# A change to a kernel

A Trainium2 kernel in raw Bass. Each change is traced through the code before it is run; then its result is given, and at the end why.

## The inputs

From the reference program:

~~~python
kernel_name = 'mk_rec_standalone_d1_rec_r8_16dac0'
~~~

The reference program's inputs, by name, type and shape:

~~~text
r_keys: float32 [512, 1024, 64]
r_queries: float32 [512, 64]
L0_rec_W_att: float32 [64, 64]
L0_rec_gru_Wx: float32 [64, 192]
L0_rec_gru_Wh: float32 [64, 192]
L0_rec_gru_b_in: float32 [192]
L0_rec_gru_b_rec: float32 [192]
L0_rec_agru_Wx: float32 [64, 128]
L0_rec_agru_Wh: float32 [64, 128]
L0_rec_agru_b: float32 [128]
~~~

## The kernel

This version passes the check below. Parts that the changes do not touch are left out, as marked.

~~~python
from contextlib import ExitStack
import concourse.bass as bass
from concourse import mybir
F32 = mybir.dt.float32
BF16 = mybir.dt.bfloat16
ALU = mybir.AluOpType
ACT = mybir.ActivationFunctionType
AX_X = mybir.AxisListType.X
P = 128
CHUNK = 4
BODY = 2 * CHUNK
def recurrent_attention_kernel(nc, keys_t, queries_t, weight_columns, bias_columns, agru_b_row, out):
    n_chunks, _, chunk_cols = keys_t.shape
    U = weight_columns.shape[0]
    COLS = chunk_cols // CHUNK
    T = n_chunks * CHUNK
    GC = COLS // 2
    GROUPS = (0, 1)
    HALVES = P // U
    TM = T // P
    BM = HALVES * COLS // P
    assert HALVES == 2 and GC == P and T % BODY == 0
    BODIES = T // BODY
    ROW0 = BODY
    PAIRS = 32 // BODY
    outs_dram = nc.dram_tensor("gru_outputs", (BODIES, 2, P, CHUNK, COLS), F32).ap()
    logits_dram = nc.dram_tensor("logits", (T + ROW0, HALVES, COLS), F32).ap()
    attn_dram = nc.dram_tensor("attention", (HALVES, T, COLS), F32).ap()
# ... lines 29 to 31 left out
    with ExitStack() as ctx:
        def sb(name, shape, dtype=F32):
            return ctx.enter_context(nc.sbuf_tensor(name, shape, dtype))
        def bank(name):
            return ctx.enter_context(nc.psum_tensor(name, [P, 512], F32))
        def sem(name):
            return ctx.enter_context(nc.semaphore(name))
        def sems(name):
            return [sem(f"{name}_{'ab'[g]}") for g in GROUPS]
        PARTS = ((0, slice(0, GC // 2)), (1, slice(GC // 2, GC)))
        def part_sems(name):
            return [[sem(f"{name}_{'ab'[g]}{part}") for part, _ in PARTS] for g in GROUPS]
        def parity_sems(name):
            return [[sem(f"{name}_{'ab'[g]}_{('even', 'odd')[parity]}") for parity in range(2)] for g in GROUPS]
        weights = sb("weights", [P, 11, U])
        GX_Z, GX_R, GX_H, GH_Z, GH_R, GH_H, AX_R, AX_C, AH_R, AH_C, ATT = range(11)
        BIASES = 6
        B_R, B_Z, B_RH, B_XH, B_AR, B_AC = range(BIASES)
# ... lines 50 to 71 left out
        attn = sb("attn", [P, 2, CHUNK, COLS])
        attn_rest = sb("attn_rest", [P, 2, COLS])
        a_new = sb("a_new", [P, 2, COLS])
        a_kept = sb("a_kept", [P, 2, COLS])
        state = sb("state", [P, 2, COLS])
        r_bank = [bank(f"r_bank_{'ab'[g]}") for g in GROUPS]
        z_bank = [bank(f"z_bank_{'ab'[g]}") for g in GROUPS]
        c_bank = [bank(f"c_bank_{'ab'[g]}") for g in GROUPS]
# ... lines 80 to 85 left out
        x_loaded = [sem("x_loaded_0"), sem("x_loaded_1")]
        x_used = sem("x_used")
        h_ready, r_summed, rh_summed, z_summed = sems("h_ready"), sems("r_summed"), sems("rh_summed"), sems("z_summed")
        xr_summed, xz_summed, xh_summed = sems("xr_summed"), sems("xz_summed"), sems("xh_summed")
        z_ready, zr_ready = sems("z_ready"), sems("z_rest_ready")
        gated_ready, cand_ready, new_ready = part_sems("gated_ready"), part_sems("cand_ready"), part_sems("new_ready")
# ... lines 92 to 100 left out
        a_loaded = [sem("a_loaded_0"), sem("a_loaded_1")]
        axr_summed, axc_summed, ar_summed, rc_summed = (
            sems(name) for name in ("axr_summed", "axc_summed", "ar_summed", "rc_summed"))
        rest_ready = sem("rest_ready")
        agated_ready, acand_ready = sems("agated_ready"), sems("acand_ready")
        r_ready, ar_ready, anew_ready = parity_sems("r_ready"), parity_sems("ar_ready"), parity_sems("anew_ready")
        s_ready, akept_ready = sems("s_ready"), sems("akept_ready")
        out_stored, table_loaded = sem("out_stored"), sem("table_loaded")
        FIRST, HALF = BODY + 1, BODY // 2
        def seen_by_pe(s, g):
            return s + 2 if g == 0 else (s + 1 if s else FIRST)
        def by_parity(s):
            return s % BODY // 2 + 1
        ANEW = [s // 2 + 1 + s % 2 for s in range(BODY)]
        def gcols(g):
            return slice(g * GC, (g + 1) * GC)
        def hid_part(g):
            return c_bank[g][:, 0:GC]
        def inp_part(g):
            return c_bank[g][:, GC:2 * GC]
        def lanes(half):
            return slice(half * U, (half + 1) * U)
        def h_at(s):
            s = s % BODY
            return h[:, s // CHUNK, s % CHUNK, :]
        def x_at(s):
            s = s % BODY
            return x[:, s // CHUNK, s % CHUNK, :]
        def attn_at(s):
            return attn[:, s // CHUNK, s % CHUNK, :]
        N_WEIGHT_DMAS = HALVES + 1
        N_TURN = TM * BM
        PER_COPY = 4
        N_COPY = N_TURN // PER_COPY
        assert TM == 2 * PER_COPY and BM == 4
        def turn_bank(n):
            return (r_bank + z_bank)[n % 4]
        block = ctx.enter_context(nc.Block())
        @block.sync
        def _(sp):
            def load_x(dram, k, b):
                for half in range(HALVES):
                    rows = lanes(half)
                    src = (dram[k, b, rows] if isinstance(k, int)
                           else dram[bass.ds(k, 1), b, rows].rearrange("a p s c -> (a p) s c"))
                    sp.dma_start(x[lanes(1 - half), b], src).then_inc(x_loaded[b], 16)
            def store_outs(k, b):
                for g in GROUPS:
                    if isinstance(k, int) and b == 1:
                        sp.wait_ge(h_last[g], 1)
                    else:
                        sp.wait_ge(z_summed[g], k * BODY + (CHUNK * (b + 1) + 2))
                dst = (outs_dram[k, b] if isinstance(k, int)
                       else outs_dram[bass.ds(k, 1), b].rearrange("a p s c -> (a p) s c"))
                sp.dma_start(dst, h[:, b]).then_inc(outs_stored[b], 16)
            def store_logits(k):
                sp.wait_ge(logits_copied, k * BODY + BODY)
                for half in range(HALVES):
                    dst = (logit_bodies[k, half] if isinstance(k, int)
                           else logit_bodies[bass.ds(k, 1), half].rearrange("a i c -> (a i) c"))
                    sp.dma_start(dst, logit_rows[half * U:half * U + BODY, :]).then_inc(logits_stored, 16)
            def load_attn(k, b):
                for half in range(HALVES):
                    src = (attn_bodies[k, b, half].rearrange("(a s) c -> a s c", a=1) if isinstance(k, int)
                           else attn_bodies[bass.ds(k, 1), b, half])
                    sp.dma_start(attn[lanes(half), b],
                                 src.broadcast_to((U, CHUNK, COLS))).then_inc(a_loaded[b], 16)
            with nc.allow_non_contiguous_dma("biases of one column each"):
                sp.dma_start(bias_raw[:], bias_columns.rearrange("(a u) n -> a n u", a=1)).then_inc(bias_raw_loaded, 16)
# ... lines 170 to 183 left out
            with sp.Fori(0, BODIES - 1) as k:
                for b in range(2):
                    sp.wait_ge(x_used, k * BODY + CHUNK * (b + 1))
                    load_x(keys, k + 1, b)
                    if b == 0:
                        store_logits(k)
                    store_outs(k, b)
            sp.wait_ge(x_loaded[0], 32 * BODIES)
            sp.sem_inc(x_loaded[0], 32)
            def load_rows(m0, m1, part):
                for half in range(HALVES):
                    sp.dma_start(time_rows[:, m0:m1, half * COLS:(half + 1) * COLS],
                                 logits_dram[ROW0 + m0 * P:ROW0 + m1 * P, half].rearrange("(m p) c -> p m c", p=P)
                                 ).then_inc(rows_loaded[part], 16)
            EARLY = (ROW0 + (TM - 1) * P) // BODY
# ... lines 199 to 203 left out
            store_logits(BODIES)
            sp.wait_ge(logits_stored, 32 * (BODIES + 2))
            load_rows(TM - 1, TM, 1)
            for b in range(2):
                sp.wait_ge(outs_stored[b], 16 * (BODIES + 1))
            sp.wait_ge(x_used, T)
            sp.wait_ge(x_last, 1)
            for b in range(2):
# ... lines 212 to 220 left out
                load_attn(0, b)
            sp.wait_ge(attn_stored[1], 16 * HALVES)
            with sp.Fori(0, BODIES - 1) as k:
                for b in range(2):
                    sp.wait_ge(x_used, k * BODY + (T + CHUNK * (b + 1)))
                    load_x(outs_dram, k + 1, b)
                    for g in GROUPS:
                        sp.wait_ge(s_ready[g], k * BODY + (CHUNK * (b + 1) + 1))
                    sp.wait_ge(rest_ready, k * BODY + (CHUNK * (b + 1) + 1))
                    load_attn(k + 1, b)
            for loaded, count in ((x_loaded[0], 2 * BODIES + 1), (a_loaded[0], BODIES)):
                sp.wait_ge(loaded, 32 * count)
                sp.sem_inc(loaded, 32)
            for g in GROUPS:
                sp.wait_ge(s_ready[g], T + 1)
            sp.dma_start(out, state[:, (T - 1) % 2, :]).then_inc(out_stored, 16)
            sp.wait_ge(out_stored, 16)
        @block.gpsimd
        def _(pool):
            nc.gpsimd.memset(ident[:], 0.0).then_inc(id_zeroed, 1)
            pool.wait_ge(id_zeroed, 1)
            nc.gpsimd.affine_select(out=ident[:], in_=ident[:], compare_op=ALU.not_equal, fill=1.0, base=0,
                                    pattern=[[-1, P]], channel_multiplier=1).then_inc(id_ready, 1)
            for g in GROUPS:
                pool.sem_inc(kept_ready[g], 1)
                pool.sem_inc(prod_ready[g], 1)
                nc.gpsimd.memset(a_kept[:, 1, gcols(g)], 0.0).then_inc(akept_ready[g], 1)
            pool.wait_ge(qw_ready, 1)
            def product(s, g):
                nc.gpsimd.tensor_tensor(prod[:, (s - 1) % BODY, gcols(g)], h_at(s - 1)[:, gcols(g)], qw[:, gcols(g)],
                                        ALU.mult).then_inc(prod_ready[g], 1)
            with pool.Fori(0, T, BODY) as t0:
                for s in range(BODY):
                    due = t0 + (s + 2)
                    if s % 4 == 0:
                        summed = t0 + (s + 5)
                    for g in GROUPS:
                        pool.wait_ge(z_ready[g], due)
                        nc.gpsimd.tensor_tensor(kept[:, g], z_gate[:, g], h_at(s - 1)[:, gcols(g)],
                                                ALU.mult).then_inc(kept_ready[g], 1)
                        if g == 0 and s % 4 == 0:
                            pool.wait_ge(logits_summed, summed)
                        product(s, g)
            for g in GROUPS:
                pool.wait_ge(h_last[g], 1)
                product(BODY, g)
            with pool.Fori(0, T, BODY) as t0:
                for s in range(BODY):
                    done, due = t0 + (s + 1), t0 + (s + 2)
                    for g in GROUPS:
                        pool.wait_ge(s_ready[g], done)
                        if g == 0:
                            pool.wait_ge(rest_ready, due)
                        nc.gpsimd.tensor_tensor(a_kept[:, s % 2, gcols(g)], attn_rest[:, s % 2, gcols(g)],
                                                state[:, (s - 1) % 2, gcols(g)], ALU.mult).then_inc(akept_ready[g], 1)
        @block.scalar
        def _(act):
            for g in GROUPS:
                act.sem_inc(z_ready[g], 1)
                act.sem_inc(zr_ready[g], FIRST)
            act.sem_inc(r_ready[1][1], HALF)
            act.sem_inc(ar_ready[1][1], HALF)
            act.sem_inc(rest_ready, 1)
            act.wait_ge(consts_ready, 3)
            nc.scalar.activation(r_gate[:, 0, 0:1], prod[:, BODY - 2, 0:1], ACT.Sigmoid).then_inc(table_loaded, 1)
            act.wait_ge(table_loaded, 1)
            def copy_logits(t0):
                act.wait_ge(logits_summed, t0 + (BODY + 2))
                act.wait_ge(logits_stored, t0 * PAIRS + 32)
                nc.scalar.activation(logit_rows[:], logit_bank[:, 0:COLS], ACT.Copy).then_inc(logits_copied, BODY)
            with act.Fori(0, T, BODY) as t0:
                for s in range(BODY):
                    if s == 2:
                        copy_logits(t0)
                    due = t0 + (s + 2)
                    for g in GROUPS:
                        act.wait_ge(r_summed[g], due)
                        nc.scalar.activation(r_gate[:, g], r_bank[g][:, 0:GC], ACT.Sigmoid).then_inc(r_ready[g][s % 2], 1)
                        act.wait_ge(z_summed[g], due)
                        nc.scalar.activation(z_gate[:, g], z_bank[g][:, 0:GC], ACT.Sigmoid).then_inc(z_ready[g], 1)
                        nc.scalar.activation(z_rest[:, g], z_bank[g][:, 0:GC], ACT.Sigmoid,
                                             scale=-1.0).then_inc(zr_ready[g], 1)
            copy_logits(T)
            for m in range(BM):
                act.wait_ge(stat_ready, m + 1)
                nc.scalar.activation(batch_rows[:, m], batch_rows[:, m], ACT.Exp, bias=softmax_stat[:, 1, m:m + 1],
                                     accum_out=softmax_stat[:, 2, m:m + 1]).then_inc(exp_ready, 1)
            nc.scalar.activation(r_gate[:, 0, 0:1], prod[:, BODY - 2, 0:1], ACT.Sigmoid).then_inc(table_loaded, 1)
            act.wait_ge(table_loaded, 2)
            for m in range(BM):
                act.wait_ge(back, 2 * m + 2)
                nc.scalar.activation(time_rows[:, PER_COPY:, m * P:(m + 1) * P],
                                     turn_bank(2 * m + 1)[:].rearrange("p (k c) -> p k c", k=PER_COPY),
                                     ACT.Copy).then_inc(back_copied_late, 1)
            def rest(s):
                nc.scalar.activation(attn_rest[:, s % 2], attn_at(s % BODY), ACT.Copy, bias=1.0,
                                     scale=-1.0).then_inc(rest_ready, 1)
            act.wait_ge(a_loaded[0], 32)
            rest(0)
            with act.Fori(0, T, BODY) as t0:
                for s in range(BODY):
                    done, due = t0 + (s + 1), t0 + (s + 2)
                    for g in GROUPS:
                        act.wait_ge(ar_summed[g], due)
                        nc.scalar.activation(r_gate[:, g], r_bank[g][:, 0:GC], ACT.Sigmoid).then_inc(ar_ready[g][s % 2], 1)
                        if g == 0:
                            act.wait_ge(akept_ready[1], done)
                            if (s + 1) % CHUNK == 0:
                                act.wait_ge(a_loaded[(s + 1) // CHUNK % 2], t0 * PAIRS + 32 * (1 + (s + 1) // BODY))
                            rest(s + 1)
        @block.vector
        def _(dve):
            nc.vector.memset(bias_w[:], 0.0).then_inc(split_done, 1)
            nc.vector.memset(ones[:], 1.0).then_inc(consts_ready, 1)
            nc.vector.memset(row_sum[:], 0.0).then_inc(sel_zeroed, 1)
            nc.vector.memset(prod[:, BODY - 2], 0.0).then_inc(consts_ready, 1)
            dve.wait_ge(sel_zeroed, 1)
# ... lines 338 to 350 left out
            nc.vector.tensor_tensor(bias_left[:, 1], bias_left[:, 0], bias_part[:, 1], ALU.subtract).then_inc(split_done, 1)
            dve.wait_ge(split_done, 6)
            nc.vector.tensor_copy(bias_part[:, 2], bias_left[:, 1]).then_inc(split_done, 1)
            dve.wait_ge(qw_summed, 1)
            nc.vector.tensor_copy(qw[:], logit_bank[:, 0:COLS]).then_inc(qw_ready, 1)
            for g in GROUPS:
                for q in (*gated_ready[g], cand_ready[g][0], *new_ready[g], agated_ready[g]):
                    dve.sem_inc(q, 1)
                for q in (cand_ready[g][1], acand_ready[g]):
                    dve.sem_inc(q, FIRST)
                nc.vector.memset(h_at(-1)[:, gcols(g)], 0.0).then_inc(h_ready[g], 1)
                nc.vector.memset(a_new[:, 1, gcols(g)], 0.0).then_inc(anew_ready[g][1], 1)
                dve.sem_inc(anew_ready[g][1], HALF)
                if g == 1:
                    dve.sem_inc(anew_ready[g][0], HALF)
            nc.vector.memset(state[:, 1, gcols(0)], 0.0).then_inc(s_ready[0], 1)
            def vec_parts(g):
                return vec_bank[:, g * GC:(g + 1) * GC], vec_bank[:, (2 + g) * GC:(3 + g) * GC]
            def gru_gated(due, s, g):
                dve.wait_ge(rh_summed[g], due)
                dve.wait_ge(r_ready[g][s % 2], by_parity(s))
                for part, c in PARTS:
                    nc.vector.tensor_tensor(gated[:, g, c], hid_part(g)[:, c], r_gate[:, g, c],
                                            ALU.mult).then_inc(gated_ready[g][part], 1)
            def gru_cand(due, s, g):
                cand, _ = vec_parts(g)
                for part, c in PARTS:
                    dve.wait_ge(gated_ready[g][part], due)
                    nc.vector.tensor_tensor(cand[:, c], inp_part(g)[:, c], gated[:, g, c],
                                            ALU.add).then_inc(cand_ready[g][part], 1)
            def gru_new(due, s, g):
                cand, new = vec_parts(g)
                for part, c in PARTS:
                    dve.wait_ge(cand_ready[g][part], (due, s % BODY + 2)[part])
                    if part == 0:
                        dve.wait_ge(zr_ready[g], s % BODY + 2)
                    nc.vector.scalar_tensor_tensor(new[:, c], cand[:, c], 0.0, z_rest[:, g, c],
                                                   ALU.max, ALU.mult).then_inc(new_ready[g][part], 1)
            def gru_h(due, stored, s, g):
                _, new = vec_parts(g)
                for part, c in PARTS:
                    dve.wait_ge(new_ready[g][part], due)
                    if part == 0:
                        dve.wait_ge(kept_ready[g], due)
                        if g == 0 and s % CHUNK == 0:
                            dve.wait_ge(outs_stored[s // CHUNK % 2], stored)
                    last = nc.vector.tensor_tensor(h_at(s)[:, gcols(g)][:, c], new[:, c], kept[:, g, c], ALU.add)
                last.then_inc(h_ready[g], 1)
            for s in range(T):
                for g in GROUPS:
# ... lines 401 to 404 left out
            for n in range(N_COPY):
# ... lines 406 to 409 left out
                if part == 1:
# ... lines 411 to 413 left out
                    nc.vector.tensor_scalar(softmax_stat[:, 1, m:m + 1], softmax_stat[:, 0, m:m + 1], -1.0, None,
                                            ALU.mult).then_inc(stat_ready, 1)
            for m in range(BM):
                dve.wait_ge(exp_ready, m + 1)
                nc.vector.reciprocal(softmax_stat[:, 3, m:m + 1], softmax_stat[:, 2, m:m + 1]).then_inc(stat_ready, 1)
                dve.wait_ge(stat_ready, BM + m + 1)
                nc.vector.tensor_scalar(batch_rows[:, m], batch_rows[:, m], softmax_stat[:, 3, m:m + 1], None,
                                        ALU.mult).then_inc(probs_ready, 1)
            for m in range(BM):
                dve.wait_ge(back, 2 * m + 1)
                nc.vector.tensor_copy(time_rows[:, 0:PER_COPY, m * P:(m + 1) * P],
                                      turn_bank(2 * m)[:].rearrange("p (k c) -> p k c", k=PER_COPY)
                                      ).then_inc(back_copied, 1)
            def agru_gated(due, s, g):
                dve.wait_ge(ar_ready[g][s % 2], by_parity(s))
                dve.wait_ge(rc_summed[g], due)
                nc.vector.tensor_tensor(gated[:, g], hid_part(g), r_gate[:, g], ALU.mult).then_inc(agated_ready[g], 1)
            def agru_cand(due, s, g):
                cand, _ = vec_parts(g)
                dve.wait_ge(agated_ready[g], due)
                dve.wait_ge(axc_summed[g], due)
                nc.vector.tensor_tensor(cand, z_bank[g][:, 0:GC], gated[:, g], ALU.add).then_inc(acand_ready[g], 1)
            def agru_new(due, pairs, s, g):
                cand, _ = vec_parts(g)
                dve.wait_ge(acand_ready[g], s % BODY + 2)
                if g == 0 and s % CHUNK == 0:
                    dve.wait_ge(a_loaded[s // CHUNK % 2], pairs)
                nc.vector.scalar_tensor_tensor(a_new[:, s % 2, gcols(g)], cand, 0.0, attn_at(s % BODY)[:, gcols(g)],
                                               ALU.max, ALU.mult).then_inc(anew_ready[g][s % 2], 1)
            def agru_sum(done, s, g):
                dve.wait_ge(akept_ready[g], done)
                dve.wait_ge(anew_ready[g][s % 2], ANEW[s % BODY])
                nc.vector.tensor_tensor(state[:, s % 2, gcols(g)], a_new[:, s % 2, gcols(g)],
                                        a_kept[:, s % 2, gcols(g)], ALU.add).then_inc(s_ready[g], 1)
            for s in range(T):
                loaded = 32 * (s // BODY + 1)
                agru_gated(s + 2, s, 0)
                agru_sum(s + 1, s - 1, 1)
                agru_cand(s + 2, s, 0)
                agru_new(s + 2, loaded, s, 0)
                agru_gated(s + 2, s, 1)
                agru_sum(s + 2, s, 0)
                agru_cand(s + 2, s, 1)
                agru_new(s + 2, loaded, s, 1)
            agru_sum(T + 1, T - 1, 1)
        @block.tensor
        def _(pe):
            def own(dst, w, moving, start, stop):
                for half in range(HALVES):
                    last = nc.tensor.matmul(dst[lanes(half)], weights[lanes(half), w], moving[lanes(half)],
                                            start=start, stop=stop, skip_group_check=True)
                return last
            def from_x(dst, w, moving, start, then=None):
                for half in range(HALVES):
                    if half == 1 and then:
                        pe.wait_ge(*then)
                    last = nc.tensor.matmul(dst[lanes(half)], weights[lanes(1 - half), w], moving[lanes(1 - half)],
                                            start=start, stop=False, skip_group_check=True)
                return last
            def add_bias(dst, part, stop=False, taken=None):
                for half in range(HALVES):
                    last = nc.tensor.matmul(dst[lanes(half)], bias_w[lanes(1 - half), part], ones[lanes(1 - half)],
                                            start=False, stop=stop, skip_group_check=True)
                    if half == 0 and taken:
                        last.then_inc(*taken)
                return last
            def alone():
                pe.wait_ge(consts_ready, 3)
            counts = [pe.alloc_register(f"pe_count_{i}") for i in range(4)]
            pe.wait_ge(w_loaded, 16 * N_WEIGHT_DMAS)
            own(logit_bank[:, 0:COLS], ATT, q_t[:], True, True).then_inc(qw_summed, 1)
            for g in GROUPS:
                for q in (r_summed[g], rh_summed[g], z_summed[g], ar_summed[g], rc_summed[g], axc_summed[g]):
# ... lines 487 to 490 left out
            pe.wait_ge(bias_loaded, 16 * 3 * HALVES)
            def gru_x_r(g, s, first_taken=None, taken=None):
                last = from_x(r_bank[g][:, 0:GC], GX_R, x_at(s)[:, gcols(g)], True)
                if first_taken:
                    last.then_inc(*first_taken)
                add_bias(r_bank[g][:, 0:GC], B_R, taken=taken).then_inc(xr_summed[g], 1)
            def gru_x_z(g, s, first_taken=None, taken=None):
                last = from_x(z_bank[g][:, 0:GC], GX_Z, x_at(s)[:, gcols(g)], True)
                if first_taken:
                    last.then_inc(*first_taken)
                add_bias(z_bank[g][:, 0:GC], B_Z, taken=taken).then_inc(xz_summed[g], 1)
            def gru_x_h(g, s, then=None, used=None, first_taken=None, taken=None):
                from_x(inp_part(g), GX_H, x_at(s)[:, gcols(g)], True, then)
                last = add_bias(inp_part(g), B_XH, taken=used)
                if first_taken:
                    last.then_inc(*first_taken)
                add_bias(hid_part(g), B_RH, taken=taken).then_inc(xh_summed[g], 1)
            def logit(i, g, last):
                for half in range(HALVES):
                    mm = nc.tensor.matmul(logit_bank[lanes(half), gcols(g)],
                                          row_sum[lanes(half), BODY - 1 - i:BODY - 1 - i + U],
                                          prod[lanes(half), i, gcols(g)],
                                          start=(i == 0 and g == 0), stop=last, skip_group_check=True)
                return mm
            pe.wait_ge(x_loaded[0], 32)
            gru_x_r(0, 0)
            gru_x_z(0, 0)
            gru_x_h(0, 0)
            pe.wait_ge(xr_summed[0], 1)
            for g in GROUPS:
                for q in (zr_ready[g], cand_ready[g][1], acand_ready[g]):
                    pe.wait_ge(q, FIRST)
                pe.wait_ge(anew_ready[g][1], HALF + 1)
            for q in (anew_ready[1][0], r_ready[1][1], ar_ready[1][1]):
                pe.wait_ge(q, HALF)
            copied, loads = counts[:2]
            pe.reg_mov(copied, BODY)
            pe.reg_mov(loads, 32)
            with pe.Fori(0, T, BODY):
                for s in range(BODY):
                    for g in GROUPS:
# ... lines 532 to 534 left out
                        pe.wait_ge(h_ready[g], s + 1)
                        own(r_bank[g][:, 0:GC], GH_R, hs, False, True).then_inc(r_summed[g], 1)
                        pe.wait_ge(r_ready[o][(n - 1) % 2], by_parity(n - 1))
                        if g == 1 and n % CHUNK == 0:
                            pe.wait_ge(x_loaded[n // CHUNK % 2], loads)
                        gru_x_r(o, n, (zr_ready[g], -BODY) if first else (h_ready[g], -BODY) if final else None,
                                (cand_ready[g][1], -BODY) if first else None)
                        if g == 1 and n == CHUNK:
                            pe.reg_add(loads, loads, 32)
                        pe.wait_ge(xz_summed[g], s + 1)
                        own(z_bank[g][:, 0:GC], GH_Z, hs, False, True).then_inc(z_summed[g], 1)
                        pe.wait_ge(xh_summed[g], s + 1)
                        own(hid_part(g), GH_H, hs, False, True).then_inc(rh_summed[g], 1)
                        pe.wait_ge(zr_ready[o], seen_by_pe(s, o))
                        gru_x_z(o, n, (xz_summed[g], -BODY) if final else None, (xh_summed[g], -BODY) if final else None)
                        pe.wait_ge(prod_ready[g], s + 1)
# ... lines 551 to 557 left out
                        elif final:
                            mm.then_inc(prod_ready[g], -BODY)
                        pe.wait_ge(cand_ready[o][1], seen_by_pe(s, o))
                        seen = (r_ready[o][(n - 1) % 2], -HALF) if (n - 1) % BODY >= BODY - 2 else None
                        used = (x_used, CHUNK) if g == 0 and s % CHUNK == CHUNK - 1 else None
# ... lines 563 to 576 left out
            for g in GROUPS:
                pe.wait_ge(zr_ready[g], FIRST)
            for n in range(N_COPY):
                part, m = n // BM, n % BM
# ... lines 581 to 584 left out
                for k in range(PER_COPY):
                    last = nc.tensor.transpose(turn_bank(n)[:, k * P:(k + 1) * P],
                                               time_rows[:, part * PER_COPY + k, m * P:(m + 1) * P], ident[:])
                last.then_inc(turned, 1)
            for n in range(N_COPY):
                m, part = n // 2, n % 2
# ... lines 591 to 593 left out
                for k in range(PER_COPY):
                    last = nc.tensor.transpose(turn_bank(n)[:, k * P:(k + 1) * P],
                                               batch_rows[:, m, (part * PER_COPY + k) * P:(part * PER_COPY + k + 1) * P],
                                               ident[:])
                last.then_inc(back, 1)
            pe.wait_ge(back_copied, BM)
            pe.wait_ge(back_copied_late, BM)
            def agru_x_r(g, s, first_taken=None):
                last = from_x(r_bank[g][:, 0:GC], AX_R, x_at(s)[:, gcols(g)], True)
                if first_taken:
                    last.then_inc(*first_taken)
                add_bias(r_bank[g][:, 0:GC], B_AR).then_inc(axr_summed[g], 1)
            def agru_x_c(g, s, used=None, taken=None):
                last = from_x(z_bank[g][:, 0:GC], AX_C, x_at(s)[:, gcols(g)], True)
                if used:
                    last.then_inc(*used)
                add_bias(z_bank[g][:, 0:GC], B_AC, True, taken).then_inc(axc_summed[g], 1)
            def from_kept(g, s):
                return a_kept[:, (s - 1) % 2, gcols(g)]
            pe.wait_ge(x_loaded[0], 32 * (BODIES + 2))
            agru_x_r(0, 0)
            agru_x_c(0, 0)
            pe.wait_ge(akept_ready[0], 1)
            own(c_bank[0][:, 0:GC], AH_C, from_kept(0, 0), True, False)
            pe.wait_ge(axr_summed[0], 1)
            own(r_bank[0][:, 0:GC], AH_R, from_kept(0, 0), False, False)
            count, loads = counts[:2], counts[2:]
            def agru_state(g, s, n):
                ns = a_new[:, (s - 1) % 2, gcols(g)]
                o = 1 - g
                pe.wait_ge(anew_ready[g][(s - 1) % 2], ANEW[s - 1])
                own(r_bank[g][:, 0:GC], AH_R, ns, False, True).then_inc(ar_summed[g], 1)
                pe.wait_ge(ar_ready[o][(n - 1) % 2], by_parity(n - 1))
                if g == 1 and n % CHUNK == 0:
                    b = n // CHUNK % 2
                    pe.wait_ge(x_loaded[b], loads[b])
                    pe.reg_add(loads[b], loads[b], 32)
                agru_x_r(o, n, (acand_ready[g], -BODY) if s == 0 else None)
                own(hid_part(g), AH_C, ns, False, True).then_inc(rc_summed[g], 1)
            def agru_ahead(g, s, n):
                o = 1 - g
                alone()
                pe.wait_ge(agated_ready[o], count[n % 2])
                pe.wait_ge(akept_ready[o], count[n % 2])
                last = own(hid_part(o), AH_C, from_kept(o, n), True, False)
                seen = (n - 2) % BODY
                if seen in (BODY - 2, BODY - 1):
                    last.then_inc(anew_ready[o][seen % 2], -HALF)
                pe.wait_ge(axr_summed[o], n + 1)
                last = own(r_bank[o][:, 0:GC], AH_R, from_kept(o, n), False, False)
                if (n - 1) % BODY >= BODY - 2:
                    last.then_inc(ar_ready[o][(n - 1) % 2], -HALF)
                pe.wait_ge(acand_ready[o], seen_by_pe(s, o))
                agru_x_c(o, n, (x_used, CHUNK) if g == 0 and s % CHUNK == CHUNK - 1 else None,
                         (axr_summed[o], -BODY) if s == BODY - 1 else None)
            pe.reg_mov(count[0], 1)
            pe.reg_mov(loads[1], 32 * (BODIES + 1))
            pe.reg_mov(loads[0], 32 * (BODIES + 3))
            agru_state(0, 0, 0)
            with pe.Fori(0, T, BODY):
                for s in range(BODY):
                    agru_ahead(0, s, s)
                    pe.reg_add(count[(s + 1) % 2], count[s % 2], 1)
                    agru_state(1, s, s + 1)
                    agru_ahead(1, s, s + 1)
                    agru_state(0, (s + 1) % BODY, s + 1 if s < BODY - 1 else 0)
def kernel(r_keys, r_queries, L0_rec_W_att, L0_rec_gru_Wx, L0_rec_gru_Wh, L0_rec_gru_b_in, L0_rec_gru_b_rec,
           L0_rec_agru_Wx, L0_rec_agru_Wh, L0_rec_agru_b):
    import numpy as np
    import concourse.bacc as bacc
    from concourse.bass_utils import run_bass_kernel_spmd
    B, T, E = r_keys.shape
    half = B // 2
    keys = np.asarray(r_keys).reshape(2, half, T // CHUNK, CHUNK, E)
    arrays = {
        "keys_t": keys.transpose(2, 0, 4, 3, 1).reshape(T // CHUNK, 2 * E, CHUNK * half),
        "queries_t": np.asarray(r_queries).reshape(2, half, -1).transpose(0, 2, 1).reshape(-1, half),
        "weight_columns": np.concatenate([np.asarray(w) for w in (
            L0_rec_gru_Wx, L0_rec_gru_Wh, L0_rec_agru_Wx, L0_rec_agru_Wh, np.asarray(L0_rec_W_att).T)], axis=1),
        "bias_columns": np.concatenate([np.asarray(b).reshape(-1, E) for b in (
            L0_rec_gru_b_in, L0_rec_gru_b_rec, L0_rec_agru_b)]).T,
        "agru_b_row": np.tile(np.asarray(L0_rec_agru_b).reshape(1, 2, 1, E), (1, 1, 2, 1)).reshape(1, 2, 2 * E),
    }
    arrays = {k: np.ascontiguousarray(v) for k, v in arrays.items()}
    nc = bacc.Bacc("TRN2", target_bir_lowering=False, num_devices=1)
    args = [nc.dram_tensor(f"in_{k}", v.shape, F32, kind="ExternalInput").ap() for k, v in arrays.items()]
    out = nc.dram_tensor("out_state", (2 * E, half), F32, kind="ExternalOutput").ap()
    recurrent_attention_kernel(nc, *args, out)
    r = run_bass_kernel_spmd(nc, [{f"in_{k}": v for k, v in arrays.items()}], core_ids=[0])
    state = r.results[0]["out_state"]
    return np.ascontiguousarray(state.reshape(2, E, half).transpose(0, 2, 1).reshape(B, E))
~~~

## The check

Each version is built for the chip and then run in the instruction-level simulator with its race detector on. The run must end, and the outputs must be finite and agree with the reference within bounds. A version can fail by a data race, a semaphore race, a deadlock, NaN or inf, wrong values, a read of memory that it has not written, or a refusal by the build. The simulator fills memory that was never written with NaN and refuses most reads of bytes that still belong to an earlier tile. The race detector takes semaphore waits and drains, with what follows from them, as order. Queue order serves between TensorE's matmuls and transposes, except in the row-tile case below; on another engine it does not order a compute instruction's write after an earlier compute instruction's read, whatever the distance. It also counts as data races, when nothing orders them, two engines on one PSUM bank and 32-partition quadrant, reads included; two matmuls from different row tiles of one tiling mode into one bank and quadrant; and two Pool instructions in which different Q7 cores both read or both write the same 16 partitions, the cores being counted from each operand's start partition. A wait on an engine's compute instruction covers its earlier compute instructions. Most reads of SBUF or PSUM bytes last written under another tensor's name are refused, padding included.

## Change 1, to the kernel above

~~~diff
--- before.py
+++ after.py
@@ -224,15 +224,14 @@
                 for b in range(2):
                     sp.wait_ge(x_used, k * BODY + (T + CHUNK * (b + 1)))
                     load_x(outs_dram, k + 1, b)
-                    for g in GROUPS:
-                        sp.wait_ge(s_ready[g], k * BODY + (CHUNK * (b + 1) + 1))
                     sp.wait_ge(rest_ready, k * BODY + (CHUNK * (b + 1) + 1))
+                    sp.wait_ge(s_ready[1], k * BODY + (CHUNK * (b + 1) + 1))
                     load_attn(k + 1, b)
             for loaded, count in ((x_loaded[0], 2 * BODIES + 1), (a_loaded[0], BODIES)):
                 sp.wait_ge(loaded, 32 * count)
                 sp.sem_inc(loaded, 32)
-            for g in GROUPS:
-                sp.wait_ge(s_ready[g], T + 1)
+            sp.wait_ge(acand_ready[1], T + 1)
+            sp.wait_ge(s_ready[1], T + 1)
             sp.dma_start(out, state[:, (T - 1) % 2, :]).then_inc(out_stored, 16)
             sp.wait_ge(out_stored, 16)
         @block.gpsimd
@@ -244,7 +243,9 @@
             for g in GROUPS:
                 pool.sem_inc(kept_ready[g], 1)
                 pool.sem_inc(prod_ready[g], 1)
-                nc.gpsimd.memset(a_kept[:, 1, gcols(g)], 0.0).then_inc(akept_ready[g], 1)
+                for parity in (1, 0):
+                    nc.gpsimd.memset(a_kept[:, parity, gcols(g)], 0.0).then_inc(akept_ready[g], 1)
+            nc.gpsimd.memset(state[:, 1, gcols(1)], 0.0).then_inc(s_ready[1], 1)
             pool.wait_ge(qw_ready, 1)
             def product(s, g):
                 nc.gpsimd.tensor_tensor(prod[:, (s - 1) % BODY, gcols(g)], h_at(s - 1)[:, gcols(g)], qw[:, gcols(g)],
@@ -264,22 +265,27 @@
             for g in GROUPS:
                 pool.wait_ge(h_last[g], 1)
                 product(BODY, g)
+            def next_kept(s, g):
+                nc.gpsimd.tensor_tensor(a_kept[:, (s + 1) % 2, gcols(g)], attn_rest[:, (s + 1) % 2, gcols(g)],
+                                        state[:, s % 2, gcols(g)], ALU.mult).then_inc(akept_ready[g], 1)
             with pool.Fori(0, T, BODY) as t0:
                 for s in range(BODY):
-                    done, due = t0 + (s + 1), t0 + (s + 2)
-                    for g in GROUPS:
-                        pool.wait_ge(s_ready[g], done)
-                        if g == 0:
-                            pool.wait_ge(rest_ready, due)
-                        nc.gpsimd.tensor_tensor(a_kept[:, s % 2, gcols(g)], attn_rest[:, s % 2, gcols(g)],
-                                                state[:, (s - 1) % 2, gcols(g)], ALU.mult).then_inc(akept_ready[g], 1)
+                    due = t0 + (s + 2)
+                    pool.wait_ge(acand_ready[1], due)
+                    pool.wait_ge(rest_ready, due)
+                    next_kept(s, 0)
+                    pool.wait_ge(anew_ready[1][s % 2], ANEW[s])
+                    pool.wait_ge(akept_ready[1], due)
+                    nc.gpsimd.tensor_tensor(state[:, s % 2, gcols(1)], a_new[:, s % 2, gcols(1)],
+                                            a_kept[:, s % 2, gcols(1)], ALU.add).then_inc(s_ready[1], 1)
+                    pool.wait_ge(s_ready[1], due)
+                    next_kept(s, 1)
         @block.scalar
         def _(act):
             for g in GROUPS:
                 act.sem_inc(z_ready[g], 1)
                 act.sem_inc(zr_ready[g], FIRST)
             act.sem_inc(r_ready[1][1], HALF)
-            act.sem_inc(ar_ready[1][1], HALF)
             act.sem_inc(rest_ready, 1)
             act.wait_ge(consts_ready, 3)
             nc.scalar.activation(r_gate[:, 0, 0:1], prod[:, BODY - 2, 0:1], ACT.Sigmoid).then_inc(table_loaded, 1)
@@ -316,7 +322,6 @@
                 nc.scalar.activation(attn_rest[:, s % 2], attn_at(s % BODY), ACT.Copy, bias=1.0,
                                      scale=-1.0).then_inc(rest_ready, 1)
             act.wait_ge(a_loaded[0], 32)
-            rest(0)
             with act.Fori(0, T, BODY) as t0:
                 for s in range(BODY):
                     done, due = t0 + (s + 1), t0 + (s + 2)
@@ -328,6 +333,8 @@
                             if (s + 1) % CHUNK == 0:
                                 act.wait_ge(a_loaded[(s + 1) // CHUNK % 2], t0 * PAIRS + 32 * (1 + (s + 1) // BODY))
                             rest(s + 1)
+            act.wait_ge(ar_summed[0], T + 2)
+            act.sem_inc(ar_ready[0][0], 1)
         @block.vector
         def _(dve):
             nc.vector.memset(bias_w[:], 0.0).then_inc(split_done, 1)
@@ -354,15 +361,12 @@
             dve.wait_ge(qw_summed, 1)
             nc.vector.tensor_copy(qw[:], logit_bank[:, 0:COLS]).then_inc(qw_ready, 1)
             for g in GROUPS:
-                for q in (*gated_ready[g], cand_ready[g][0], *new_ready[g], agated_ready[g]):
+                for q in (*gated_ready[g], cand_ready[g][0], *new_ready[g], agated_ready[g], acand_ready[g]):
                     dve.sem_inc(q, 1)
-                for q in (cand_ready[g][1], acand_ready[g]):
-                    dve.sem_inc(q, FIRST)
+                dve.sem_inc(cand_ready[g][1], FIRST)
                 nc.vector.memset(h_at(-1)[:, gcols(g)], 0.0).then_inc(h_ready[g], 1)
                 nc.vector.memset(a_new[:, 1, gcols(g)], 0.0).then_inc(anew_ready[g][1], 1)
                 dve.sem_inc(anew_ready[g][1], HALF)
-                if g == 1:
-                    dve.sem_inc(anew_ready[g][0], HALF)
             nc.vector.memset(state[:, 1, gcols(0)], 0.0).then_inc(s_ready[0], 1)
             def vec_parts(g):
                 return vec_bank[:, g * GC:(g + 1) * GC], vec_bank[:, (2 + g) * GC:(3 + g) * GC]
@@ -435,33 +439,33 @@
                 nc.vector.tensor_tensor(cand, z_bank[g][:, 0:GC], gated[:, g], ALU.add).then_inc(acand_ready[g], 1)
             def agru_new(due, pairs, s, g):
                 cand, _ = vec_parts(g)
-                dve.wait_ge(acand_ready[g], s % BODY + 2)
+                dve.wait_ge(acand_ready[g], s + 2)
                 if g == 0 and s % CHUNK == 0:
                     dve.wait_ge(a_loaded[s // CHUNK % 2], pairs)
                 nc.vector.scalar_tensor_tensor(a_new[:, s % 2, gcols(g)], cand, 0.0, attn_at(s % BODY)[:, gcols(g)],
                                                ALU.max, ALU.mult).then_inc(anew_ready[g][s % 2], 1)
-            def agru_sum(done, s, g):
-                dve.wait_ge(akept_ready[g], done)
-                dve.wait_ge(anew_ready[g][s % 2], ANEW[s % BODY])
-                nc.vector.tensor_tensor(state[:, s % 2, gcols(g)], a_new[:, s % 2, gcols(g)],
-                                        a_kept[:, s % 2, gcols(g)], ALU.add).then_inc(s_ready[g], 1)
+            def agru_sum(due, s):
+                dve.wait_ge(akept_ready[0], due)
+                dve.wait_ge(anew_ready[0][s % 2], ANEW[s % BODY])
+                nc.vector.tensor_tensor(state[:, s % 2, gcols(0)], a_new[:, s % 2, gcols(0)],
+                                        a_kept[:, s % 2, gcols(0)], ALU.add).then_inc(s_ready[0], 1)
             for s in range(T):
                 loaded = 32 * (s // BODY + 1)
                 agru_gated(s + 2, s, 0)
-                agru_sum(s + 1, s - 1, 1)
                 agru_cand(s + 2, s, 0)
                 agru_new(s + 2, loaded, s, 0)
                 agru_gated(s + 2, s, 1)
-                agru_sum(s + 2, s, 0)
+                agru_sum(s + 2, s)
                 agru_cand(s + 2, s, 1)
                 agru_new(s + 2, loaded, s, 1)
-            agru_sum(T + 1, T - 1, 1)
         @block.tensor
         def _(pe):
-            def own(dst, w, moving, start, stop):
+            def own(dst, w, moving, start, stop, *taken):
                 for half in range(HALVES):
                     last = nc.tensor.matmul(dst[lanes(half)], weights[lanes(half), w], moving[lanes(half)],
                                             start=start, stop=stop, skip_group_check=True)
+                    if half < len(taken) and taken[half]:
+                        last.then_inc(*taken[half])
                 return last
             def from_x(dst, w, moving, start, then=None):
                 for half in range(HALVES):
@@ -518,11 +522,10 @@
             gru_x_h(0, 0)
             pe.wait_ge(xr_summed[0], 1)
             for g in GROUPS:
-                for q in (zr_ready[g], cand_ready[g][1], acand_ready[g]):
+                for q in (zr_ready[g], cand_ready[g][1]):
                     pe.wait_ge(q, FIRST)
                 pe.wait_ge(anew_ready[g][1], HALF + 1)
-            for q in (anew_ready[1][0], r_ready[1][1], ar_ready[1][1]):
-                pe.wait_ge(q, HALF)
+            pe.wait_ge(r_ready[1][1], HALF)
             copied, loads = counts[:2]
             pe.reg_mov(copied, BODY)
             pe.reg_mov(loads, 32)
@@ -598,65 +601,77 @@
                 last.then_inc(back, 1)
             pe.wait_ge(back_copied, BM)
             pe.wait_ge(back_copied_late, BM)
-            def agru_x_r(g, s, first_taken=None):
-                last = from_x(r_bank[g][:, 0:GC], AX_R, x_at(s)[:, gcols(g)], True)
-                if first_taken:
-                    last.then_inc(*first_taken)
+            def agru_x_r(g, n):
+                from_x(r_bank[g][:, 0:GC], AX_R, x_at(n)[:, gcols(g)], True)
                 add_bias(r_bank[g][:, 0:GC], B_AR).then_inc(axr_summed[g], 1)
-            def agru_x_c(g, s, used=None, taken=None):
-                last = from_x(z_bank[g][:, 0:GC], AX_C, x_at(s)[:, gcols(g)], True)
+            def agru_x_c(g, n, used=None, taken=None):
+                last = from_x(z_bank[g][:, 0:GC], AX_C, x_at(n)[:, gcols(g)], True)
                 if used:
                     last.then_inc(*used)
                 add_bias(z_bank[g][:, 0:GC], B_AC, True, taken).then_inc(axc_summed[g], 1)
-            def from_kept(g, s):
-                return a_kept[:, (s - 1) % 2, gcols(g)]
-            pe.wait_ge(x_loaded[0], 32 * (BODIES + 2))
-            agru_x_r(0, 0)
-            agru_x_c(0, 0)
-            pe.wait_ge(akept_ready[0], 1)
-            own(c_bank[0][:, 0:GC], AH_C, from_kept(0, 0), True, False)
-            pe.wait_ge(axr_summed[0], 1)
-            own(r_bank[0][:, 0:GC], AH_R, from_kept(0, 0), False, False)
-            count, loads = counts[:2], counts[2:]
-            def agru_state(g, s, n):
-                ns = a_new[:, (s - 1) % 2, gcols(g)]
-                o = 1 - g
-                pe.wait_ge(anew_ready[g][(s - 1) % 2], ANEW[s - 1])
-                own(r_bank[g][:, 0:GC], AH_R, ns, False, True).then_inc(ar_summed[g], 1)
-                pe.wait_ge(ar_ready[o][(n - 1) % 2], by_parity(n - 1))
-                if g == 1 and n % CHUNK == 0:
+            def a_cols(t, s, g):
+                return t[:, s % 2, gcols(g)]
+            def half_taken(q, s):
+                return (q[s % 2], -HALF) if s % BODY >= BODY - 2 else None
+            def first_r(s, taken=None):
+                pe.wait_ge(axr_summed[0], s + 2)
+                own(r_bank[0][:, 0:GC], AH_R, a_cols(a_kept, s, 0), False, False, None, taken)
+            def first_new(s):
+                pe.wait_ge(anew_ready[0][s % 2], ANEW[s])
+                own(r_bank[0][:, 0:GC], AH_R, a_cols(a_new, s, 0), False, True).then_inc(ar_summed[0], 1)
+                agru_x_c(0, s + 1, None, half_taken(ar_ready[0], s))
+            def second_r(s, taken=None):
+                pe.wait_ge(axr_summed[1], s + 2)
+                own(r_bank[1][:, 0:GC], AH_R, a_cols(a_kept, s, 1), False, False,
+                    half_taken(anew_ready[1], s - 1), taken)
+            def first_sum(s):
+                pe.wait_ge(s_ready[0], s + 2)
+                own(hid_part(0), AH_C, a_cols(state, s, 0), True, True).then_inc(rc_summed[0], 1)
+                own(hid_part(1), AH_C, a_cols(a_kept, s, 1), True, False,
+                    half_taken(anew_ready[0], s), half_taken(ar_ready[1], s))
+            def second_new(s, n, m):
+                pe.wait_ge(anew_ready[1][s % 2], ANEW[s])
+                own(r_bank[1][:, 0:GC], AH_R, a_cols(a_new, s, 1), False, True).then_inc(ar_summed[1], 1)
+                pe.wait_ge(ar_ready[0][(n - 1) % 2], by_parity(n - 1))
+                if n % CHUNK == 0:
                     b = n // CHUNK % 2
                     pe.wait_ge(x_loaded[b], loads[b])
                     pe.reg_add(loads[b], loads[b], 32)
-                agru_x_r(o, n, (acand_ready[g], -BODY) if s == 0 else None)
-                own(hid_part(g), AH_C, ns, False, True).then_inc(rc_summed[g], 1)
-            def agru_ahead(g, s, n):
-                o = 1 - g
-                alone()
-                pe.wait_ge(agated_ready[o], count[n % 2])
-                pe.wait_ge(akept_ready[o], count[n % 2])
-                last = own(hid_part(o), AH_C, from_kept(o, n), True, False)
-                seen = (n - 2) % BODY
-                if seen in (BODY - 2, BODY - 1):
-                    last.then_inc(anew_ready[o][seen % 2], -HALF)
-                pe.wait_ge(axr_summed[o], n + 1)
-                last = own(r_bank[o][:, 0:GC], AH_R, from_kept(o, n), False, False)
-                if (n - 1) % BODY >= BODY - 2:
-                    last.then_inc(ar_ready[o][(n - 1) % 2], -HALF)
-                pe.wait_ge(acand_ready[o], seen_by_pe(s, o))
-                agru_x_c(o, n, (x_used, CHUNK) if g == 0 and s % CHUNK == CHUNK - 1 else None,
-                         (axr_summed[o], -BODY) if s == BODY - 1 else None)
-            pe.reg_mov(count[0], 1)
+                agru_x_r(0, n)
+                own(hid_part(1), AH_C, a_cols(a_new, s, 1), False, True,
+                    (s_ready[0], -BODY) if s == BODY - 1 and n > 1 else None).then_inc(rc_summed[1], 1)
+                agru_x_c(1, m, (x_used, CHUNK) if m % CHUNK == CHUNK - 1 else None)
+            count, loads = counts[:2], counts[2:]
+            pe.wait_ge(x_loaded[0], 32 * (BODIES + 2))
+            for g in GROUPS:
+                agru_x_r(g, 0)
+                pe.wait_ge(akept_ready[g], 1)
+                pe.wait_ge(axr_summed[g], 1)
+                own(r_bank[g][:, 0:GC], AH_R, a_cols(a_kept, 1, g), False, False)
+            pe.wait_ge(anew_ready[0][1], ANEW[BODY - 1])
+            own(r_bank[0][:, 0:GC], AH_R, a_cols(a_new, 1, 0), False, True).then_inc(ar_summed[0], 1)
+            agru_x_c(0, 0)
+            pe.wait_ge(s_ready[0], 1)
+            own(hid_part(0), AH_C, a_cols(state, 1, 0), True, True).then_inc(rc_summed[0], 1)
+            own(hid_part(1), AH_C, a_cols(a_kept, 1, 1), True, False, (anew_ready[0][1], -HALF))
+            pe.reg_mov(count[0], 2)
             pe.reg_mov(loads[1], 32 * (BODIES + 1))
             pe.reg_mov(loads[0], 32 * (BODIES + 3))
-            agru_state(0, 0, 0)
+            second_new(BODY - 1, 1, 0)
             with pe.Fori(0, T, BODY):
                 for s in range(BODY):
-                    agru_ahead(0, s, s)
+                    final = s == BODY - 1
+                    alone()
+                    pe.wait_ge(akept_ready[0], count[s % 2])
+                    first_r(s, (axr_summed[0], -BODY) if final else None)
+                    pe.wait_ge(ar_ready[1][s % 2], by_parity(s))
+                    agru_x_r(1, s + 1)
+                    first_new(s)
+                    pe.wait_ge(akept_ready[1], count[s % 2])
                     pe.reg_add(count[(s + 1) % 2], count[s % 2], 1)
-                    agru_state(1, s, s + 1)
-                    agru_ahead(1, s, s + 1)
-                    agru_state(0, (s + 1) % BODY, s + 1 if s < BODY - 1 else 0)
+                    second_r(s, (axr_summed[1], -BODY) if final else None)
+                    first_sum(s)
+                    second_new(s, s + 2, s + 1)
 def kernel(r_keys, r_queries, L0_rec_W_att, L0_rec_gru_Wx, L0_rec_gru_Wh, L0_rec_gru_b_in, L0_rec_gru_b_rec,
            L0_rec_agru_Wx, L0_rec_agru_Wh, L0_rec_agru_b):
     import numpy as np
~~~

### Trace

1. The diff, hunk by hunk.
- SP: drops the `s_ready[0]` waits. Final waits become `acand_ready[1]` and `s_ready[1]`, both at T+1.
- Pool start: zeroes both parities of `a_kept` and also `state[:, 1, gcols(1)]`.
- Pool loop: `next_kept(s, g)` computes the kept part of step s+1. Pool also does the group 1 sum.
- ACT: removes the `ar_ready[1][1]` preset and `rest(0)`, and adds a final `sem_inc(ar_ready[0][0], 1)`.
- DVE: `acand_ready` starts at 1 and is never lowered. The `anew_ready[1][0]` preset goes, and `agru_sum` serves group 0 only.
- PE: `own` gains per-half increments, and the attention loop is rewritten over `r_bank`, `z_bank`, `c_bank`, with decrements on `axr_summed`, `ar_ready`, `anew_ready`, `s_ready[0]`.

2. Kept and rest counts. `akept_ready[g]` is 2 after the memsets, and `next_kept(s)` makes it s+3. Kept of step s is therefore value s+2, which is what `agru_sum(s + 2, s)`, Pool's `due` and PE's `count` (starting at 2) wait for. `rest_ready` starts at 1 and `rest(s+1)` makes it s+2, which equals Pool's `due`. Step 0 needs kept = 0, which the parity 0 memset supplies, so `rest(0)` is not needed. `attn_rest[:, 0]` is first written by `rest(2)` and first read by `next_kept(1)`. The counts agree.

3. Can `rest(s+1)` overwrite a live `attn_rest`? Its parity was last read by `next_kept(s-2)`, whose group 1 instruction makes `akept_ready[1]` s+1. ACT waits for `done` = s+1, and that covers the earlier group 0 read.

4. Pool hazards at step s.
- `next_kept(s,0)` reads `state[s%2]` of group 0 without waiting on `s_ready[0]`. `acand_ready[1] >= s+2` comes from `agru_cand(s,1)`, which DVE queues after `agru_sum(s)`, so the wait covers it.
- It overwrites `a_kept` of step s-1. PE read that in `first_r(s-1)`, before `second_new(s-1)` raised `rc_summed[1]`, for which `agru_gated(s,1)` waited. Ordered.
- The Pool sum writes `state[s%2]` of group 1, last read by `next_kept(s-2,1)`. The wait `akept_ready[1] >= s+2` is met by `next_kept(s-1,1)`, a later Pool instruction.
- `next_kept(s,1)` overwrites what Pool's sum of s-1 read. `s_ready[1] >= s+2` covers that read.

5. Can DVE overwrite `a_new` of group 1 while Pool still reads it? `agru_new(s+2,1)` follows `rc_summed[1]` from `second_new(s+1)`. That follows `second_r(s+1)`, before which PE waits `akept_ready[1] >= s+3`, made by `next_kept(s,1)` after Pool's sum of s. Ordered. For `state` of group 0, `agru_sum(s)` waits for `next_kept(s-1,0)`, and PE's `first_sum(s-2)` is behind `rc_summed[0]`.

6. `axr_summed`. The start leaves [0] = 2 (bias of steps 0 and 1) and [1] = 1. In trip 0 `first_r` waits for 2 on [0], and `agru_x_r(1, 1)` raises [1] to 2 for `second_r`. At s = 7 both waits ask for 9 and both get -8. [0] then rises to 2 in `second_new(7, 9, 8)`. Stale 9 in the next body? `first_new(7)` feeds ACT, DVE and later PE waits, so the decrements complete first.

7. `ar_ready`. With no preset, [1][0] reads 1, 2, 3, 4 at steps 0, 2, 4, 6. `first_sum(6)` takes 4 after waiting `s_ready[0] >= 8`, and `agru_sum(6)` is queued after `agru_gated(6,1)`, so DVE's wait is past. ACT's step 8 follows `second_new(7)`. DVE's wait at step 8 cannot see the stale 4, since `agru_gated(7,1)` waited for `second_new(6)`. [0][0] is lowered in `agru_x_c(0, 7)` after `anew_ready[0]` of step 6, and `agru_cand(7,0)` waits for that instruction's group through `axc_summed[0]`. Odd parity is the same one step later.

8. `anew_ready`. ANEW is 1,2,2,3,3,4,4,5. Both odd semaphores start at 5. The start takes 4 from [0][1] and `second_r(0)` takes 4 from [1][1], leaving 1 before step 1 makes 2. Could Pool at s = 1 see the stale 5? It first waits `acand_ready[1] >= 3`, behind `second_new(0)`, hence behind `second_r(0)`. At s = 7 `second_r` lowers [1][0] after `akept_ready[1] >=` step 6's successor, so Pool's wait for step 6 is past. `first_sum` lowers [0] only after `agru_sum` passed its wait.

9. `s_ready[0]`: 1 at the start, 9 at s = 7, lowered to 1 by half 0 of the last `own` in `second_new`. DVE's next increment, `agru_sum(8)`, follows `agru_gated(8,1)`, which waits for half 1 of that same `own`. Could `first_sum(8)` see 9? `second_r(8)` waits for `axr_summed[1] >= 2`, raised by a matmul issued after that `own`. The Trainium skill's TensorE page says matmuls complete in program order. Closed.

10. PSUM.
- `first_sum` writes `c_bank[0]` after `anew_ready[0]` and `c_bank[1]` after `s_ready[0]`, which covers `agru_gated(s,1)`.
- `z_bank[g]` is rewritten only after `anew_ready[g]`, so after `agru_cand` read it.
- `r_bank` is rewritten only after `ar_ready`.
- Row tiles: `from_x` and `add_bias` use `lanes(1 - half)`, `own` uses `lanes(half)`. They meet only in `r_bank`, where `axr_summed` separates bias from `own` and `ar_ready` separates the next bias.
- `x_r` and `hid` each begin with `start=True`, and the rest accumulates into the same columns, as the skill's PSUM page requires of the first matmul.

11. x and attention loads. `agru_x_c(1, m)` is the last reader of x at m; m = 3 and 7 fall at s = 2 and 6, adding 8 a body. PE waits for the next loads at n = 4 and 8 (s = 2 and 6). Chunk 0 of the next body needs only m = 3, so no cycle arises. SP's `rest_ready` target now means `rest` of the following chunk's first step. For b = 1 that needs chunk 0 of body k+1, already issued at b = 0. `s_ready[1]` at 8k+4(b+1)+1 covers both groups' `agru_new` reads.

12. Last trips. `second_new` at s = T-1 waits `ar_ready[0][0] >= 1`, though ACT has no step T. ACT's `ar_summed[0] >= T + 2` is met by `first_new(T-1)` (1 preset, 2 at the start, T+2 at the end), and its `sem_inc` supplies the 1. The preset of 1 sits in left-out lines; the old loop's first wait for 2 after one increment implies it. Pool's last `rest_ready >= T+1` is met by `rest(T)`, whose load count SP tops up. The output DMA waits for `agru_cand(T-1,1)`, after `agru_sum(T-1)`, and for Pool's sum, T+1.

13. Values. Group 0's candidate uses AH_C times `state`; group 1's uses kept plus new. The two forms are equal, as is the reset gate's sum. Each `own` half carries at most one increment: in the last `own` of `second_new`, `rc_summed` sits on half 1, the decrement on half 0.

14. No fault stands. The riskiest new access is Pool reading `a_new` and group 0's `state` across engines. It is closed for the reads by `pool.wait_ge(acand_ready[1], due)` and `pool.wait_ge(anew_ready[1][s % 2], ANEW[s])`, and for the overwrites by the `akept_ready[0]` wait in `agru_sum` and by PE's `akept_ready[1]` wait before `second_r`. The forecast is a pass.

Verdict before the run: it passes the check (chance of passing: 88 in 100).

### Result

The version passed the check.

## Why change 1 passed

A near version read memory that it had not written, or went out of bounds:

~~~text
RuntimeError: Attempt to read data for sbuf tensor attn (id: 29) accessed memory that's uninitialized
~~~

From that version to this one:

~~~diff
--- before.py
+++ after.py
@@ -225,6 +225,6 @@
                     sp.wait_ge(x_used, k * BODY + (T + CHUNK * (b + 1)))
                     load_x(outs_dram, k + 1, b)
+                    sp.wait_ge(rest_ready, k * BODY + (CHUNK * (b + 1) + 1))
                     sp.wait_ge(s_ready[1], k * BODY + (CHUNK * (b + 1) + 1))
-                    sp.wait_ge(rest_ready, k * BODY + CHUNK * (b + 1))
                     load_attn(k + 1, b)
             for loaded, count in ((x_loaded[0], 2 * BODIES + 1), (a_loaded[0], BODIES)):
@@ -322,4 +322,5 @@
                 nc.scalar.activation(attn_rest[:, s % 2], attn_at(s % BODY), ACT.Copy, bias=1.0,
                                      scale=-1.0).then_inc(rest_ready, 1)
+            act.wait_ge(a_loaded[0], 32)
             with act.Fori(0, T, BODY) as t0:
                 for s in range(BODY):
@@ -333,4 +334,6 @@
                                 act.wait_ge(a_loaded[(s + 1) // CHUNK % 2], t0 * PAIRS + 32 * (1 + (s + 1) // BODY))
                             rest(s + 1)
+            act.wait_ge(ar_summed[0], T + 2)
+            act.sem_inc(ar_ready[0][0], 1)
         @block.vector
         def _(dve):
~~~

The place where it could most easily have broken is ACT's first read of `attn`. With `rest(0)` gone, `act.wait_ge(a_loaded[0], 32)` looks idle, but `rest(1)` at s = 0 reads `attn_at(1)`, in chunk 0. Its other gates are `ar_summed[0] >= 2`, met by PE's start-up matmul (preset in left-out lines), and `akept_ready[1] >= 1`, met by a Pool memset. Neither follows `load_attn(0, b)`. The later `a_loaded` wait comes only at s = 3, for `rest(4)`.

The near version lacks that line, and its message names `attn` as uninitialized. The message does not name the reader; `rest(1)` is the likely one, since DVE's `agru_new` waits for `a_loaded` itself. From `rest(2)` on, `ar_summed[0] >= 3` comes from `first_new(0)`, behind `agru_new(0, 0)` and its load wait.

The deciding rule comes from the code and the message: a consumer of a DMA-loaded buffer needs an order after the load, here a wait that reaches the DMA's full count. The Trainium skill's DMA page agrees that only the completed count shows the data landed.

The SP hunk does not bear on it: the old target 4 already covers `rest(3)`. The tail `sem_inc` feeds the last `ar_ready[0][0]` wait; without it a hang there is likely, not run.

The trace in hindsight. The forecast was right. No conclusion is found false, but one reason in step 6 is short: `first_new(7)` covers only the decrement of `axr_summed[0]`, because `second_r(7)`, which lowers `axr_summed[1]`, is issued after it. For `axr_summed[1]` the order comes from PE's `ar_ready[1][0]` wait at s = 0 of the next body, which follows ACT's step 8 and so `second_new(7)`. The handshake counts of steps 2 to 9 recount correctly, including ANEW 1, 2, 2, 3, 3, 4, 4, 5 and the `axr_summed` fall from 9 to 1. Step 12 found the tail increment and rested its preset of 1 on left-out lines; the pass supports that count.

The gap is the first load. Step 2 dropped `rest(0)` as not needed, and step 11 treated only reloads, so the kept `act.wait_ge(a_loaded[0], 32)` was never credited with guarding `rest(1)`. Step 14 therefore named another access as riskiest. The pass settles the checker's view of the counts, not the chip.

To carry over. When the first consumer of a DMA-loaded buffer is removed, check which later consumer on that engine relied on the wait placed before it, and whether its other waits reach the load.
